# A change to a kernel

A Trainium2 kernel in Tile. Each change is traced through the code before it is run; then its result is given, and at the end why.

## The inputs

From the reference program:

~~~python
kernel_name = 'mk_gnn_preln_d4_gnn_r16_3c1c4b'
~~~

The reference program's inputs, by name, type and shape:

~~~text
x: float32 [3125, 128]
src: int32 [100000]
dst: int32 [100000]
edge_type_16: int32 [100000]
edge_weight: float32 [100000]
L0_gnn_W1: float32 [128, 128]
L0_gnn_a_src1: float32 [4, 32]
L0_gnn_a_dst1: float32 [4, 32]
L0_gnn_b1: float32 [128]
L0_gnn_W2: float32 [128, 128]
L0_gnn_a_src2: float32 [4, 32]
L0_gnn_a_dst2: float32 [4, 32]
L0_gnn_b2: float32 [128]
L1_gnn_weights: float32 [4, 128, 128]
L2_gnn_Wself1: float32 [128, 128]
L2_gnn_Wneigh1: float32 [128, 128]
L2_gnn_b1: float32 [128]
L2_gnn_Wself2: float32 [128, 128]
L2_gnn_Wneigh2: float32 [128, 128]
L2_gnn_b2: float32 [128]
L2_gnn_Wself3: float32 [128, 128]
L2_gnn_Wneigh3: float32 [128, 128]
L2_gnn_b3: float32 [128]
L2_gnn_Wskip1: float32 [128, 128]
L2_gnn_Wskip2: float32 [128, 128]
L2_gnn_g1: float32 [128]
L2_gnn_beta1: float32 [128]
L2_gnn_g2: float32 [128]
L2_gnn_beta2: float32 [128]
L2_gnn_g3: float32 [128]
L2_gnn_beta3: float32 [128]
L2_gnn_a1: float32 []
L2_gnn_a2: float32 []
L2_gnn_a3: float32 []
L3_gnn_edge_emb_W: float32 [16, 32]
L3_gnn_msg_W: float32 [128, 160]
L3_gnn_msg_b: float32 [128]
L3_gnn_upd_W: float32 [128, 128]
L3_gnn_upd_b: float32 [128]
L3_gnn_ln_g: float32 [128]
L3_gnn_ln_b: float32 [128]
~~~

## The kernel

This version passes the check below. Parts that the changes do not touch are left out, as marked.

~~~python
from contextlib import ExitStack
import concourse.bass as bass
import concourse.tile as tile
from concourse import mybir
from concourse._compat import with_exitstack
F32 = mybir.dt.float32
BF16 = mybir.dt.bfloat16
I32 = mybir.dt.int32
U8 = mybir.dt.uint8
FP8 = mybir.dt.float8e4
AF = mybir.ActivationFunctionType
OP = mybir.AluOpType
AX = mybir.AxisListType
PSUM = bass.MemoryType.PSUM
DRAM = bass.MemoryType.DRAM
P = 128
N = 3125
NB = 25
NP = NB * P
TAIL = N - (NB - 1) * P
D = 128
E = 100000
ROWS = -(-E // P)
EP = ROWS * P
NT = 16
ET = 32
HEADS = 4
# ... lines 28 to 35 left out
GB = 5
# ... lines 37 to 40 left out
CAP = [8, 4, 3, 3] + 15 * [2] + 6 * [1]
N_SLOTS = [NB * c + NB * c % 2 for c in CAP]
BASE = [sum(N_SLOTS[:d]) * P for d in range(NB + 1)]
TABLE = BASE[NB] + 9 * NB * P
EC = 896
EPART = -(-E // EC)
EK = EC // P
ENDS = [min(ROWS, int((E * min(1.0, (d + 1) * P / N) ** 0.5 + 720) / P) + 1) for d in range(NB)]
LOW = [0] + [max(0, int((E * (d * P / N) ** 0.5 - 720) / P)) for d in range(1, NB)]
WIDE = 4
FIELDS = 8
ROOM = 32
FIRST = 5
# ... lines 54 to 60 stand in the diff
def row_bcast(ap, width):
    return bass.AP(tensor=ap.tensor, offset=ap.offset, ap=[[0, P], [1, width]])
class Gnn:
    def __init__(self, ctx, tc, a, out):
        self.tc, self.nc, self.a, self.out = tc, tc.nc, a, out
        self.const = ctx.enter_context(tc.tile_pool(name="const", bufs=1))
        self.fence = {}
        self.dram = ctx.enter_context(tc.tile_pool(name="dram", bufs=1, space=DRAM))
    def constants(self):
        nc, k = self.nc, self.const
        jp = k.tile([P, P], I32, name="jp")
        nc.gpsimd.iota(jp, pattern=[[1, P]], base=0, channel_multiplier=-1)
        self.ident = k.tile([P, P], F32, name="ident")
        nc.vector.tensor_scalar(self.ident, jp, 0.0, None, op0=OP.is_equal)
        self.ident16 = k.tile([P, P], BF16, name="ident16")
        nc.vector.tensor_copy(self.ident16, self.ident)
        self.after = k.tile([P, P], F32, name="after")
        nc.vector.tensor_scalar(self.after, jp, 0.0, None, op0=OP.is_gt)
        self.ones = k.tile([P, P], F32, name="ones")
        nc.vector.memset(self.ones, 1.0)
        self.lane = k.tile([P, P], F32, name="lane")
        nc.gpsimd.iota(self.lane, pattern=[[1, P]], base=0, channel_multiplier=0,
                       allow_small_or_imprecise_dtypes=True)
        self.part = k.tile([P, 1], F32, name="part")
        nc.gpsimd.iota(self.part, pattern=[[1, 1]], base=0, channel_multiplier=1,
                       allow_small_or_imprecise_dtypes=True)
        self.real = k.tile([P, 1], F32, name="real")
        nc.vector.tensor_scalar(self.real, self.part, float(TAIL), None, op0=OP.is_lt)
# ... lines 89 to 95 left out
    def clear_tail(self):
        last = self.x[:, NB - 1, :]
        self.nc.vector.tensor_scalar(last, last, self.real, None, op0=OP.mult)
    def to_block(self, pool, out, value):
        nc = self.nc
        whole = pool.tile(list(value.shape), I32, name="whole")
        nc.vector.tensor_copy(whole, value)
        nc.vector.tensor_scalar(whole, whole, 7, None, op0=OP.arith_shift_right)
        nc.vector.tensor_copy(out, whole)
    def scatter_sorted(self, work, psum, rec, key, nb, dst):
# ... lines 106 to 108 left out
        for b in range(nb):
            nc.vector.tensor_scalar(mask[b % 2], key, float(b), None, op0=OP.is_equal, op1=OP.add,
                                    accum_out=tot[:, b : b + 1])
# ... lines 112 to 114 left out
        both = work.tile([P, 2, nb], F32, name="both")
        nc.vector.tensor_copy(both, pre)
        upto = work.tile([P, nb], F32, name="upto")
        nc.vector.tensor_tensor_scan(upto, self.ones[:, :nb], both[:, 1, :], 0.0, op0=OP.mult, op1=OP.add)
        first = work.tile([P, nb], F32, name="first")
        nc.vector.tensor_sub(first, upto, both[:, 1, :])
        nc.vector.scalar_tensor_tensor(first, first, -1.0, both[:, 0, :], op0=OP.add, op1=OP.add)
        pos = work.tile([P, ROWS], F32, name="pos")
        nc.vector.memset(pos, 0.0)
        for b in range(nb):
            m = mask[b % 2]
            nc.vector.tensor_scalar(m, key, float(b), None, op0=OP.is_equal)
# ... lines 127 to 129 left out
            nc.vector.copy_predicated(pos, m.bitcast(I32), rank)
        idx = work.tile([P, ROWS], I32, name="idx")
        nc.vector.tensor_copy(idx, pos)
        self.scatter(dst, [(idx[:, c : c + 1], rec[:, c, :]) for c in range(ROWS)])
    def wait_for(self, ins, other):
        self.tc.add_manual_dep(ins, other.name,
                               mybir.DependencyInfo(mybir.DependencyClass.Sync, mybir.DependencyReason.DATA),
                               reason="rows are in place")
    def read(self, dma, table):
        self.wait_for(dma.ins, self.fence[table.tensor.name])
    def scatter(self, dst, parts, **bounds):
        nc, tc = self.nc, self.tc
        key = dst.tensor.name
        done = []
        for idx, rows in parts:
            st = nc.gpsimd.indirect_dma_start(
                out=dst, out_offset=bass.IndirectOffsetOnAxis(ap=idx, axis=0), in_=rows, in_offset=None, **bounds)
            tc.declare_no_dep(st.ins, group=key, reason="each row has a place of its own")
            tc.add_to_no_dep_group(key, st.ins)
# ... lines 149 to 153 left out
        self.fence[key] = fence.ins
    def sort_edges(self):
        nc, tc, a = self.nc, self.tc, self.a
        self.sorted = self.dram.tile([EP, 4], F32, name="sorted")
        halfway = self.dram.tile([EP, 4], F32, name="halfway")
        counts = self.dram.tile([NB, NB], F32, name="counts")
        with ExitStack() as s:
            work = s.enter_context(tc.tile_pool(name="sort", bufs=1))
            hot = s.enter_context(tc.tile_pool(name="hot", bufs=2))
            psum = s.enter_context(tc.tile_pool(name="sort_ps", bufs=1, space=PSUM))
            rec = work.tile([P, ROWS, 4], F32, name="rec")
            whole = E // ROWS
            rest = E - whole * ROWS
            key_s = work.tile([P, ROWS], F32, name="key_s")
            key_d = work.tile([P, ROWS], F32, name="key_d")
            for f, (name, dt, fill) in enumerate((("src", I32, 0), ("dst", I32, NP),
                                                  ("edge_type_16", I32, 0), ("edge_weight", F32, 0.0))):
                raw = work.tile([P, ROWS], dt, name="raw_" + name)
                nc.vector.memset(raw[:, rest:], fill)
                v = a[name]
                n16 = whole // 16 * 16
                for p0, p1 in ((0, n16), (n16, whole)):
# ... lines 176 to 182 left out
            per = 46
            pairs = psum.tile([NB, NB], F32, name="pairs")
            for c0 in range(0, ROWS, per):
                n = min(per, ROWS - c0)
                oh = [hot.tile([P, per, NB], BF16, name=f"oh{i}") for i in range(2)]
# ... lines 188 to 203 left out
    def slots(self, pool, work, psum, count, nb, n_slots, extra):
# ... lines 205 to 225 left out
        last = work.tile([P, nb], F32, name="last")
# ... lines 227 to 237 left out
        junk = work.tile([P, nb], F32, name="junk")
        for g in range(groups):
            at = slice(g, g + 1)
            nc.vector.tensor_scalar(junk, s_end, slot[:, at], None, op0=OP.is_le, op1=OP.add,
                                    accum_out=bucket[:, at])
# ... lines 243 to 255 left out
        ps = psum.tile([P, P], F32, name="spread_ps")
# ... lines 257 to 259 left out
        ps = psum.tile([P, P], F32, name="spread_ps")
        self.nc.tensor.transpose(ps, block, self.ident)
        self.nc.scalar.copy(out, ps)
    def slot_records(self, hot, row, g):
        r = hot.tile([P, P * 4], F32, name="records")
        self.read(self.nc.gpsimd.indirect_dma_start(
            out=r, out_offset=None, in_=self.sorted.rearrange("(r e) f -> r (e f)", e=P),
            in_offset=bass.IndirectOffsetOnAxis(ap=row[:, g : g + 1], axis=0)), self.sorted)
        return r.rearrange("p (e f) -> p e f", f=4)
    def plan_slots(self):
# ... lines 270 to 273 left out
        self.w_of = k.tile([P, g1 * P], F32, name="w_of")
# ... lines 275 to 281 left out
        with ExitStack() as s:
            work = s.enter_context(tc.tile_pool(name="plan", bufs=1))
            hot = s.enter_context(tc.tile_pool(name="plan2", bufs=2))
            psum = s.enter_context(tc.tile_pool(name="plan_ps", bufs=4, space=PSUM))
            db = work.tile([P, NB, NB], F32, name="db")
# ... lines 287 to 315 left out
        with ExitStack() as s:
            work = s.enter_context(tc.tile_pool(name="plan3", bufs=1))
            hot = s.enter_context(tc.tile_pool(name="plan4", bufs=2))
# ... lines 319 to 321 left out
            db = work.tile([P, NB], F32, name="db3")
# ... lines 323 to 340 left out
    def build_graph(self):
        nc, tc = self.nc, self.tc
        self.graph = self.dram.tile([NP * NB, 2 * P], F32, name="graph")
        per = 8
        with ExitStack() as s:
            hot = s.enter_context(tc.tile_pool(name="build", bufs=3))
# ... lines 347 to 350 left out
            def parts(prev):
                for k0 in range(0, SLOTS, per):
                    oh_s = hot.tile([P, per, P], F32, name="oh_s")
                    nc.vector.tensor_tensor(oh_s, bc(self.src_of[:, k0 : k0 + per, None], [P, per, P]),
                                            bc(self.lane[:, None, :], [P, per, P]), op=OP.is_equal)
                    oh_d = hot.tile([P, per, P], F32, name="oh_d")
                    nc.vector.tensor_tensor(oh_d, bc(self.dst_of[:, k0 : k0 + per, None], [P, per, P]),
                                            bc(self.lane[:, None, :], [P, per, P]), op=OP.is_equal)
                    oh_w = hot.tile([P, per, P], F32, name="oh_w")
# ... lines 360 to 364 left out
                            ps = psum.tile([P, 2, 2 * P], F32, name="ps")
# ... lines 366 to 374 left out
        one, row = 2 * P, NB * 2 * P
# ... lines 376 to 406 left out
    def copy(self, i, out, in_):
        if i % 2:
            self.nc.vector.tensor_copy(out, in_)
        else:
            self.nc.scalar.copy(out, in_)
# ... lines 412 to 442 left out
        ps = psum.tile([P, len(CH), 512], F32, name="ps_sum")
# ... lines 444 to 451 left out
    def survey_graph(self):
# ... lines 453 to 456 left out
        with ExitStack() as s:
            one = s.enter_context(tc.tile_pool(name="survey", bufs=1))
            stream = s.enter_context(tc.tile_pool(name="survey_g", bufs=3))
# ... lines 460 to 488 left out
    def attention(self, x, out, suffix):
        nc, tc = self.nc, self.tc
        G = NB * HEADS
        with ExitStack() as s:
# ... lines 493 to 497 left out
            bias = self.load(one, f"L0_gnn_b{suffix}", [P, 1], lambda v: v[:, None])
# ... lines 499 to 513 left out
            with ExitStack() as s2:
                tmp = s2.enter_context(tc.tile_pool(name="gat_max", bufs=1))
                stream = s2.enter_context(tc.tile_pool(name="gat_linked", bufs=3))
                psum = s2.enter_context(tc.tile_pool(name="gat_max_ps", bufs=3, space=PSUM))
                least = tmp.tile([P, HEADS], F32, name="least")
                rows = [tmp.tile([P, NP], F32, name=f"rows{i}") for i in range(HEADS)]
# ... lines 520 to 524 left out
                for b in range(NB):
                    m = stream.tile([P, NP], U8, name="m8")
                    nc.sync.dma_start(m, self.linked[b])
                    for i in range(HEADS):
                        junk = stream.tile([P, NP], BF16, name="junk", bufs=2)
                        nc.vector.tensor_tensor_reduce(junk, m, rows[i], 1.0, 0.0, op0=OP.mult, op1=OP.max,
                                                       accum_out=most[:, b, i : i + 1])
# ... lines 532 to 541 left out
            with ExitStack() as s2:
                tmp = s2.enter_context(tc.tile_pool(name="gat_w", bufs=1))
                stream = s2.enter_context(tc.tile_pool(name="gat_g", bufs=3))
# ... lines 545 to 590 left out
    def layer1(self):
        nc, tc = self.nc, self.tc
        with ExitStack() as s:
            one = s.enter_context(tc.tile_pool(name="l1", bufs=1))
            stream = s.enter_context(tc.tile_pool(name="l1_g", bufs=3))
# ... lines 596 to 616 left out
            for k in range(1, KL):
# ... lines 618 to 621 left out
                nc.vector.scalar_tensor_tensor(square, new, 1.0, v[k - 1], op0=OP.mult, op1=OP.mult,
                                               accum_out=alpha)
# ... lines 624 to 639 left out
    def layer2(self):
        nc, tc = self.nc, self.tc
        with ExitStack() as s:
            one = s.enter_context(tc.tile_pool(name="l2", bufs=1))
            stream = s.enter_context(tc.tile_pool(name="l2_g", bufs=3))
# ... lines 645 to 652 left out
            def sage(out, yT, i):
                wts = [self.load(one, f"L2_gnn_{m}{i}", [D, D]) for m in ("Wself", "Wneigh")]
                bias, gain, shift = (self.load_row(one, f"L2_gnn_{m}{i}") for m in ("b", "g", "beta"))
# ... lines 656 to 687 left out
    def layer3(self):
        nc, tc = self.nc, self.tc
        table = self.dram.tile([NB, P, NT, D], F32, name="messages")
        sums = self.dram.tile([SLOTS3, P, D], F32, name="sums")
        per = 8
        with ExitStack() as s:
# ... lines 694 to 698 left out
            with ExitStack() as s2:
                tmp = s2.enter_context(tc.tile_pool(name="l3_w", bufs=1))
                rows = s2.enter_context(tc.tile_pool(name="l3_rows", bufs=3))
# ... lines 702 to 711 left out
                for out, w, n, m in ((msgT, msg[:, :D], D, D), (updT, upd, D, D), (typeT, msg[:, D:], ET, D),
                                     (embT, emb, ET, NT)):
                    ps = psum.tile([P, 4, P], F32, name="ps4")
                    nc.tensor.transpose(ps[:n, 0, :m], w, self.ident[:m, :m])
# ... lines 716 to 723 left out
                def keep(q, n, ps):
                    for j in range(n):
                        r = rows.tile([P, NT, D], F32, name="r")
                        nc.vector.tensor_tensor(r, of_type, bc(ps[:, j, None, :], [P, NT, D]), op=OP.add)
                        nc.scalar.activation(r, r, AF.Relu)
                        nc.sync.dma_start(table[q + j], r)
                self.project(psum, [(hT, msgT)], keep)
            with ExitStack() as s2:
                hot = s2.enter_context(tc.tile_pool(name="l3_hot", bufs=3))
# ... lines 733 to 736 left out
                for k0 in range(0, SLOTS3, per):
                    oh = hot.tile([P, per, P], F32, name="oh3")
                    nc.vector.tensor_tensor(oh, bc(self.dst3_of[:, k0 : k0 + per, None], [P, per, P]),
                                            bc(self.lane[:, None, :], [P, per, P]), op=OP.is_equal)
                    m = hot.tile([P, per, D], F32, name="m3")
                    acc = acc_pool.tile([P, per, D], F32, name="acc3")
                    for j in range(per):
                        k = k0 + j
                        nc.gpsimd.indirect_dma_start(
                            out=m[:, j, :], out_offset=None, in_=table.rearrange("b p t f -> (b p t) f"),
                            in_offset=bass.IndirectOffsetOnAxis(ap=self.from3_of[:, k : k + 1], axis=0))
                        if j % 4 == 0:
                            ps = psum.tile([P, 4, D], F32, name="ps3")
                        nc.tensor.matmul(ps[:, j % 4, :], lhsT=oh[:, j, :], rhs=m[:, j, :], start=True, stop=True)
# ... lines 751 to 753 left out
                    nc.sync.dma_start(sums[k0 : k0 + per].rearrange("k p f -> p k f"), acc)
            with ExitStack() as s2:
# ... lines 756 to 758 left out
                for b in range(NB):
                    nc.gpsimd.indirect_dma_start(
                        out=agg[:, b, :], out_offset=None, in_=sums.rearrange("k p f -> (k p) f"),
                        in_offset=bass.IndirectOffsetOnAxis(ap=self.last3[:, b : b + 1], axis=0))
# ... lines 763 to 776 left out
class FastGnn(Gnn):
    def constants(self):
# ... lines 779 to 782 left out
        self.wide_dl = self.const.tile([P, sum(N_SLOTS[:WIDE])], BF16, name="wide_dl")
    def load_x(self):
        pass
    def split3(self, out, of, rest, engine=None):
        nc = self.nc
        engine = engine or nc.gpsimd
        hi, mid, lo = out
        nc.scalar.copy(hi, of)
        engine.tensor_tensor(rest, of, hi, op=OP.subtract)
        nc.scalar.copy(mid, rest)
# ... lines 793 to 799 stand in the diff
        n_pair = (NB + 1) // 2
        A = EPART
        with ExitStack() as s:
            work = s.enter_context(tc.tile_pool(name="place", bufs=1))
            hot = s.enter_context(tc.tile_pool(name="place_hot", bufs=3))
# ... lines 805 to 811 stand in the diff
            raw = {}
            loads = (("dst", I32, NP, 0, nc.sync), ("src", I32, 0, 0, nc.scalar), ("edge_weight", F32, 0.0, 0, nc.sync),
                     ("edge_type_16", I32, 0, 0, nc.scalar), ("dst_next", I32, NP, 1, nc.sync))
            for name, dt, fill, skip, queue in loads:
                raw[name] = t = tile("raw_" + name, dt)
                nc.gpsimd.memset(t[:, rest - skip :], fill)
# ... lines 818 to 829 stand in the diff
            whole_of = lambda name, of, op, n: V.tensor_scalar(name, of, n, None, op0=op)
            db_i, sb_i, pair_i = tile("db_i", I32), tile("sb_i", I32), tile("pair_i", I32)
            whole_of(db_i, raw["dst"], OP.arith_shift_right, 7)
            whole_of(sb_i, raw["src"], OP.arith_shift_right, 7)
            whole_of(pair_i, raw["src"], OP.arith_shift_right, 8)
            odd_i = tile("odd_i", I32)
            whole_of(odd_i, sb_i, OP.bitwise_and, 1)
            db, sb, pair, unit = tile("db"), tile("sb"), tile("pair"), tile("unit")
            V.tensor_copy(db, db_i)
            V.tensor_copy(pair, pair_i)
# ... lines 840 to 842 left out
            V.tensor_tensor(same[:, 1:], db[:, 1:], db[:, : EC - 1], op=OP.is_equal)
            ending = tile("ending")
            V.tensor_scalar(ending, db, db[:, EC - 1 :], None, op0=OP.is_equal)
            V.scalar_tensor_tensor(ending, pair, 1.0, ending, op0=OP.add, op1=OP.mult)
            tail = work.tile([A, n_pair], F32, name="tail")
            for b in range(n_pair):
                junk = hot.tile([A, EC], F32, name="mask")
                V.scalar_tensor_tensor(junk, ending, float(b + 1), unit, op0=OP.is_equal, op1=OP.mult,
                                       accum_out=tail[:, b : b + 1])
            row = psum.tile([P, P], F32, name="ps_small")
            nc.tensor.transpose(row[:, :A], bc(db[:, :1], [A, P]), self.ident[:A, :A])
            before = work.tile([A, A], F32, name="before")
            V.scalar_tensor_tensor(before, row[:A, :A], db[:, EC - 1 :], self.after[:A, :A], op0=OP.is_equal, op1=OP.mult)
            ps = psum.tile([P, P], F32, name="ps_small")
            nc.tensor.matmul(ps[:A, :n_pair], lhsT=before, rhs=tail, start=True, stop=True)
            carry = work.tile([A, n_pair], F32, name="carry")
            V.tensor_copy(carry, ps[:A, :n_pair])
            nc.scalar.copy(sb, sb_i)
            cap, base, step = tile("cap"), tile("base"), tile("step")
            V.tensor_scalar(cap, db, 24.0, 8.0, op0=OP.is_gt, op1=OP.mult)
            V.tensor_scalar(cap, cap, 1.0, None, op0=OP.add)
            V.tensor_scalar(base, db, float(N_SLOTS[-1]), None, op0=OP.mult)
            for d in range(NB - 1):
                for _ in range(CAP[d] - CAP[d + 1]):
                    V.scalar_tensor_tensor(cap, db, d + 0.5, cap, op0=OP.is_lt, op1=OP.add)
                more = N_SLOTS[d] - N_SLOTS[d + 1]
                if more:
                    V.tensor_scalar(step, db, d + 1.0, float(more), op0=OP.min, op1=OP.mult)
# ... lines 871 to 873 left out
            left, wrong = tile("left"), work.tile([A, 2], F32, name="wrong")
            d0, d1 = tile("d0"), tile("d1")
            nc.scalar.copy(d0, raw["dst"])
            nc.scalar.copy(d1, raw["dst_next"])
            V.scalar_tensor_tensor(left, d0, 0.0, d1, op0=OP.add, op1=OP.is_gt, accum_out=wrong[:, :1])
            rank = tile("rank")
            V.memset(rank, 1.0)
            for b in range(n_pair):
                mask = hot.tile([A, EC], F32, name="mask")
                V.scalar_tensor_tensor(mask, pair, float(b), unit, op0=OP.is_equal, op1=OP.mult)
                run = hot.tile([A, EC], F32, name="run")
                V.tensor_tensor_scan(run, same, mask, carry[:, b : b + 1], op0=OP.mult, op1=OP.add)
                V.copy_predicated(rank, mask.bitcast(I32), run)
            r_i, hi_i = tile("r_i", I32), tile("hi_i", I32)
# ... lines 888 to 896 left out
            lane, level = tile("lane_f"), tile("level_f")
            V.tensor_copy(lane, r_i)
            V.tensor_copy(level, hi_i)
            V.tensor_add(level, level, base)
            V.scalar_tensor_tensor(lane, level, float(P), lane, op0=OP.mult, op1=OP.add)
            V.tensor_scalar(lane, lane, float(TABLE - 1), 0.0, op0=OP.min, op1=OP.max)
            V.scalar_tensor_tensor(left, cap, -float(P), r, op0=OP.mult, op1=OP.add)
            V.tensor_scalar(left, left, 0.0, None, op0=OP.is_ge, op1=OP.add, accum_out=wrong[:, 1:])
            ps = psum.tile([P, P], F32, name="ps_small")
            nc.tensor.matmul(ps[:, :2], lhsT=self.ones[:A], rhs=wrong, start=True, stop=True)
            V.tensor_reduce(self.bad[:, 2:3], ps[:, :2], axis=AX.X, op=OP.add)
            V.copy_predicated(lane, bc(self.bad[:A, 2:3].bitcast(I32), [A, EC]), number)
            idx = placed.tile([P, EK, A], I32, name="idx")
            for q, n in ((0, 4), (4, EK - 4)):
                ps = psum2.tile([P, 4, A], F32, name="ps_idx")
                for j in range(n):
# ... lines 913 to 922 stand in the diff
                nc.scalar.copy(t, of_i)
                fields.append((f, t))
            t_type = tile("field_type", BF16)
            nc.scalar.copy(t_type, raw["edge_type_16"])
            fields.append((TYPE, t_type))
            for f, t in fields:
                ps = psum2.tile([P, EK, A], BF16, name="ps_rec")
                for j in range(EK):
                    nc.tensor.transpose(ps[:, j, :], t[:, j * P : (j + 1) * P], self.ident16[:A, :A])
                nc.scalar.copy(rec_of[:, :, :, f], ps)
            key = self.table.tensor.name
            self.placed = {}
            for c in ORDER:
# ... lines 936 to 942 stand in the diff
            sums = work.tile([A, NB], F32, name="sums")
            for d in range(NB):
                V.tensor_scalar(left, db, d + 0.5, None, op0=OP.is_lt, op1=OP.add, accum_out=sums[:, d : d + 1])
            ps = psum.tile([P, P], F32, name="ps_small")
            nc.tensor.matmul(ps[:, :NB], lhsT=self.ones[:A], rhs=sums, start=True, stop=True)
            upto = work.tile([P, NB], F32, name="upto")
            V.tensor_copy(upto, ps[:, :NB])
            beyond = work.tile([P, 2, NB], F32, name="beyond")
            V.memset(beyond, 0.0)
            for d in range(NB):
# ... lines 953 to 958 left out
            nc.scalar.copy(s0, raw["src"])
            for to, dt, of in ((self.src_of, I32, s0), (self.dst_of, F32, d0)):
                out = work.tile([P, A, EK], dt, name="in_order")
                for q, n in ((0, 4), (4, EK - 4)):
                    ps = psum2.tile([P, 4, A], F32, name="ps_idx")
                    for j in range(n):
                        nc.tensor.transpose(ps[:, j, :], of[:, (q + j) * P : (q + j + 1) * P], self.ident[:A, :A])
                    nc.scalar.copy(out.rearrange("p a k -> p k a")[:, q : q + n], ps[:, :n])
                nc.sync.dma_start(to, out)
    def open_build(self, s, counts):
        nc, tc = self.nc, self.tc
        self.counts = counts.tile([P, NB, NP], FP8, name="counts8")
        self.weights = self.dram.tile([NB, P, NP], F32, name="weights")
        self.wide = self.dram.tile([2, sum(N_SLOTS[:WIDE]) * P], BF16, name="wide")
        one = self.b_one = s.enter_context(tc.tile_pool(name="build", bufs=1))
        self.b_slots = s.enter_context(tc.tile_pool(name="build_s", bufs=1))
        self.b_hot = s.enter_context(tc.tile_pool(name="build_hot", bufs=2))
        self.b_out = s.enter_context(tc.tile_pool(name="build_out", bufs=3))
        self.b_ps = s.enter_context(tc.tile_pool(name="build_ps", bufs=2, space=PSUM))
        self.b_keys = s.enter_context(tc.tile_pool(name="build_keys", bufs=1, space=PSUM))
        self.lane16 = one.tile([P, P, 2], BF16, name="lane16")
# ... lines 980 to 987 stand in the diff
        cap = CAP[db]
        n_slots = N_SLOTS[db]
# ... lines 990 to 1006 stand in the diff
                    nc.scalar.copy(rowed[:rows, i], r[:rows, :, f])
                    nc.scalar.dma_start(self.wide[i, (at + a * rows) * P : (at + (a + 1) * rows) * P].rearrange(
                        "(s e) -> s e", e=P), rowed[:rows, i])
        if db < WIDE:
            nc.scalar.copy(self.wide_dl[:, at : at + n_slots], keys[:, DL, :n_slots])
        for x0 in range(0, n_slots, BATCH):
# ... lines 1013 to 1025 stand in the diff
                    break
                i, j = divmod(sb, 2)
                if j == c == 0:
                    ps = self.b_ps.tile([P, 2, 2, P], F32, name="ps_cw")
                if c == 0 and sb % 4 == 0:
                    w_out = self.b_out.tile([P, 4, P], F32, name="w_out")
                of = (slice(None), x // 2, slice(None), x % 2)
# ... lines 1033 to 1041 stand in the diff
                    nc.scalar.copy(w_out[:, q % 4 : q % 4 + n], ps[:, 1, :n])
                    if sb % 4 == 3 or sb == NB - 1:
# ... lines 1044 to 1051 stand in the diff
        nc, V = self.nc, self.nc.vector
        each = lambda v: bc(v[:, :n, None], [P, n, D])
        mean = pool.tile([P, GB], F32, name="mean")
        V.tensor_reduce(mean[:, :n], x, axis=AX.X, op=OP.add)
        V.tensor_scalar(mean[:, :n], mean[:, :n], 1.0 / D, None, op0=OP.mult)
        V.tensor_tensor(y, x, each(mean), op=OP.subtract)
        square = pool.tile([P, GB, D], F32, name="square")[:, :n]
        nc.scalar.activation(square, y, AF.Square)
        rstd = pool.tile([P, GB], F32, name="rstd")
        V.tensor_reduce(rstd[:, :n], square, axis=AX.X, op=OP.add)
# ... lines 1062 to 1064 left out
        V.tensor_tensor(y, y, each(rstd), op=OP.mult)
    def open_attention(self, one):
# ... lines 1067 to 1069 left out
        self.parts = one.tile([P, NB, HEADS, 3, F2], BF16, name="parts")
        self.wx = [one.tile([D, D + 2 * HEADS], F32, name=f"wx{i}") for i in range(2)]
        self.gat_bias = [self.load_row(one, f"L0_gnn_b{i + 1}") for i in range(2)]
    def attention_weights(self, tmp, suffix):
# ... lines 1074 to 1076 left out
        nc.scalar.copy(wx[:, :D], w)
        prod = tmp.tile([P, HEADS, HC], F32, name="prod")
        for i, name in enumerate(("src", "dst")):
# ... lines 1080 to 1082 left out
    def project_nodes(self, tmp, psum, suffix, g):
        nc = self.nc
        yT = tmp.tile([P, GB, P], F32, name="gat_xT")
        for q, n in ((0, 4), (4, 1)):
            ps = psum.tile([P, 4, P], F32, name="ps4")
            for j in range(n):
                nc.tensor.transpose(ps[:, j, :], self.x[:, g * GB + q + j, :], self.ident)
            nc.scalar.copy(yT[:, q : q + n], ps[:, :n])
        for q, n in ((0, 3), (3, 2)):
# ... lines 1092 to 1096 left out
            nc.scalar.copy(self.x[:, b : b + n], ps[:, :n, :D])
    def attention_factors(self, tmp, psum, suffix):
# ... lines 1099 to 1105 left out
        ps = psum.tile([P, 4, P], F32, name="ps4")[:, 0]
        nc.tensor.transpose(ps[: 2 * HEADS], ends.rearrange("p i h -> p (i h)"), self.ident)
        ends_of = tmp.tile([2 * HEADS, 1], F32, name="ends_of")
        nc.vector.tensor_reduce(ends_of, ps[: 2 * HEADS], axis=AX.X, op=OP.max)
        ps = psum.tile([P, 4, P], F32, name="ps4")[:, 0]
        nc.tensor.matmul(ps[:, : 2 * HEADS], lhsT=bc(ends_of, [2 * HEADS, P]),
                         rhs=self.ident[: 2 * HEADS, : 2 * HEADS], start=True, stop=True)
        nc.vector.tensor_copy(ends, ps[:, : 2 * HEADS])
        at = slice(suffix * HEADS, (suffix + 1) * HEADS)
# ... lines 1115 to 1132 left out
    def source_parts(self, tmp, g):
        nc = self.nc
        at = slice(g * GB, (g + 1) * GB)
        heads = lambda v: v.rearrange("p b (h c) -> p b h c", h=HEADS)
        r = tmp.tile([P, GB, HEADS, F2], F32, name="r")
        for i in range(2):
# ... lines 1139 to 1142 left out
            nc.scalar.copy(r[:, :, :, lo + HC], f)
        rest = tmp.tile([P, GB, HEADS, F2], F32, name="rest")
        self.split3([self.parts[:, at, :, i] for i in range(3)], r, rest, nc.vector)
    def attend(self, suffix, a, b, pools):
        nc = self.nc
        V = nc.vector
        stream, done, u_tile, acc_tile, row_of, most = pools
        n = b - a
        at, cols = slice(a, b), slice(a * P, b * P)
        parts, minus = self.parts, self.gat_small[3]
        u = done.tile([P, most, HEADS, F1], F32, name="u")[:, :n]
        acc = done.tile([P, most, HEADS, F2], F32, name="acc")[:, :n]
        for q in range(n):
            wide = u_tile()
            for sb in range(NB):
                nc.tensor.matmul(wide[:, : HEADS * 3 * F1], lhsT=self.counts[:, sb, (a + q) * P : (a + q + 1) * P],
                                 rhs=parts[:, sb, :, :, F1:], start=(sb == 0), stop=(sb == NB - 1))
            V.tensor_reduce(u[:, q], wide[:, : HEADS * 3 * F1].rearrange("p (h s f) -> p h f s", h=HEADS, s=3),
                            axis=AX.X, op=OP.add)
        for i in range(HEADS):
            row = row_of(lambda j: bc(self.sd[:, a + j, 1, i : i + 1], [P, P]), n)
            ps = acc_tile()
            for sb in range(NB):
                over = stream.tile([P, most * P], BF16, name="over")
                V.scalar_tensor_tensor(over[:, : n * P], row, minus[:, sb, i : i + 1], self.counts[:, sb, cols],
# ... lines 1168 to 1175 left out
        of = lambda i, m: bc(factor[:, at, i, :, None], [P, n, HEADS, m])
        V.tensor_tensor(u, u, acc[:, :, :, F1:], op=OP.subtract)
        V.tensor_tensor(u, u, of(3, F1), op=OP.mult)
        first = acc[:, :, :, :F1]
        V.tensor_tensor(first, first, of(2, F1), op=OP.mult)
        V.tensor_tensor(u, u, first, op=OP.add)
        V.tensor_tensor(first[:, :, :, :HC], heads(y), of(4, HC), op=OP.mult)
        nc.scalar.copy(first[:, :, :, HC], factor[:, at, 4])
        V.tensor_tensor(u, u, first, op=OP.add)
# ... lines 1185 to 1190 left out
    def graph_and_layer0(self, counts):
        nc, tc = self.nc, self.tc
        with ExitStack() as s:
            one = s.enter_context(tc.tile_pool(name="l0", bufs=1))
            self.open_attention(one)
            with ExitStack() as s2:
                tmp = s2.enter_context(tc.tile_pool(name="gat_h", bufs=1))
                two = s2.enter_context(tc.tile_pool(name="gat_r", bufs=2))
# ... lines 1199 to 1210 left out
            with ExitStack() as s2:
                stream = s2.enter_context(tc.tile_pool(name="gat_c", bufs=4))
# ... lines 1213 to 1230 left out
                with ExitStack() as s3:
                    tmp = s3.enter_context(tc.tile_pool(name="gat_h", bufs=1))
                    two = s3.enter_context(tc.tile_pool(name="gat_r", bufs=2))
# ... lines 1234 to 1239 left out
            with ExitStack() as s2:
                before = s2.enter_context(tc.tile_pool(name="l0_x", bufs=1))
                stream = s2.enter_context(tc.tile_pool(name="gat_c", bufs=8))
                rows = s2.enter_context(tc.tile_pool(name="gat_d", bufs=2))
# ... lines 1244 to 1246 left out
                x0 = before.tile([P, NB, D], F32, name="x0")
# ... lines 1248 to 1267 left out
    def layer1(self):
        nc, tc = self.nc, self.tc
        with ExitStack() as s:
# ... lines 1271 to 1292 left out
            stream = s.enter_context(tc.tile_pool(name="l1_g", bufs=3))
            for k in range(1, KL):
# ... lines 1295 to 1299 left out
                nc.vector.scalar_tensor_tensor(square, new, 1.0, v[k - 1], op0=OP.mult, op1=OP.mult,
                                               accum_out=alpha)
# ... lines 1302 to 1317 left out
    def layer2(self):
        nc, tc = self.nc, self.tc
        last = 3 * D
        with ExitStack() as s:
# ... lines 1322 to 1327 left out
            parts = one.tile([P, NB, last + 1], BF16, name="l2_parts")
# ... lines 1329 to 1331 left out
            rows = {}
# ... lines 1333 to 1340 left out
            def prepare(g, i):
# ... lines 1342 to 1364 left out
                rest = tmp.tile([P, GB, D], F32, name="rest")
                self.split3([parts[:, at, k * D : (k + 1) * D] for k in range(3)], z, rest)
            def finish(g, i):
                at = slice(g * GB, (g + 1) * GB)
                t = own[:, at]
                wide = lambda row: bc(row[:, None, :], [P, GB, D])
# ... lines 1371 to 1419 left out
    def layer3(self):
        nc, tc = self.nc, self.tc
        V = nc.vector
        pre = self.dram.tile([NP, D], F32, name="pre")
        PIECE = 16
        with ExitStack() as s:
# ... lines 1426 to 1441 left out
            with ExitStack() as s2:
                tmp = s2.enter_context(tc.tile_pool(name="l3_w", bufs=1))
                two = s2.enter_context(tc.tile_pool(name="l3_two", bufs=2))
# ... lines 1445 to 1464 left out
                whole, rest = (tmp.tile([3 * ET, D], F32, name=m) for m in ("whole_t", "rest_t"))
                V.tensor_tensor(whole, ps[: 3 * ET, 0, :], msg_b[: 3 * ET], op=OP.add)
                parts = [tmp.tile([3 * ET, D], BF16, name=f"type_part{i}") for i in range(3)]
# ... lines 1468 to 1470 left out
                for g in range(GN):
# ... lines 1472 to 1486 left out
                    rest = two.tile([P, GB, D], F32, name="rest")
# ... lines 1488 to 1490 left out
            hot = s.enter_context(tc.tile_pool(name="l3_hot", bufs=3))
            line = s.enter_context(tc.tile_pool(name="l3_line", bufs=2))
            psum = s.enter_context(tc.tile_pool(name="l3_ps2", bufs=2, space=PSUM))
            ps_one = s.enter_context(tc.tile_pool(name="l3_ps1", bufs=1, space=PSUM))
            keys = ps_one.tile([P, 512], F32, name="keys")
# ... lines 1496 to 1504 left out
            def leave(a, b):
# ... lines 1506 to 1511 left out
                whole = min(b, NB - 1)
# ... lines 1513 to 1522 left out
            def products():
                for d in range(WIDE):
                    at = sum(N_SLOTS[:d])
                    n_slots = CAP[d] * NB
                    of = keys[:, 200 * (d % 2) :][:, :n_slots]
                    nc.scalar.copy(of, self.wide_dl[:, at : at + n_slots])
                    agg = ps_one.tile([P, D], F32, name="agg_wide")
                    for x0 in range(0, n_slots, PIECE):
# ... lines 1531 to 1538 left out
                        for y0 in range(0, n, 4):
                            k = min(4, n - y0)
                            oh = hot.tile([P, 4, P], F32, name="oh_wide")
# ... lines 1542 to 1557 left out
            def fetches():
                agg, of = {}, {}
                left = list(range(WIDE, NB))
                gone = WIDE
                for c0 in range(LOW[WIDE], ROWS, PIECE):
                    n = min(PIECE, ROWS - c0)
                    typ = type_hot(self.types[:, c0 * P : (c0 + n) * P], n)
                    for y0 in range(0, n, 4):
# ... lines 1566 to 1568 left out
                        for j in range(k):
                            nc.gpsimd.indirect_dma_start(
                                out=m[:, j, :], out_offset=None, in_=pre,
                                in_offset=bass.IndirectOffsetOnAxis(ap=src_of[:, a + j : a + j + 1], axis=0))
# ... lines 1573 to 1608 left out
        whole = pool.tile([1, 1], I32, name="whole")
# ... lines 1610 to 1612 left out
            one = pool.tile([1, 1], F32, name="one")
            nc.vector.tensor_scalar(one, ps[:1], 0.5, None, op0=OP.is_gt)
            nc.vector.tensor_copy(whole, one)
        return nc.values_load(whole, min_val=0, max_val=1)
# ... lines 1617 to 1623 left out
            with tc.tile_pool(name="placed", bufs=1) as placed:
                g.place_edges(placed)
                counts = keep.enter_context(tc.tile_pool(name="counts", bufs=1, side="right"))
# ... lines 1627 to 1635 left out
            with tc.tile_pool(name="slots", bufs=1) as g.slot_pool:
# ... lines 1637 to 1674 left out
~~~

## The check

Each version is built for the chip and then run in the instruction-level simulator with its race detector on. The run must end, and the outputs must be finite and agree with the reference within bounds. A version can fail by a data race, a semaphore race, a deadlock, NaN or inf, wrong values, a read of memory that it has not written, or a refusal by the build. The simulator fills memory that was never written with NaN and refuses most reads of bytes that still belong to an earlier tile. Tile gives a tile its slot at its first write; tiles of one tag take their slots in the order in which the code first writes them, while other ready work may be reordered; a deadlock over slots is found when the kernel is built.

## Change 1, to the kernel above

~~~diff
--- before.py
+++ after.py
@@ -54,7 +54,7 @@
 ORDER = list(range(LOW[FIRST], ROWS)) + list(range(LOW[FIRST]))
 GROUPS = [(q, q + 4) for q in range(FIRST, NB, 4)] + [(0, 3), (3, 5)]
 BATCH = 8
-SL, DL, WT, TYPE = 0, 1, 2, 5
+SL, DL, WT, TYPE = 0, 1, 2, 4
 CB = [(q, min(4, NB - q)) for q in range(0, NB, 4)]
 def bc(ap, shape):
     return ap.to_broadcast(shape)
@@ -793,7 +793,7 @@
         engine.tensor_tensor(lo, rest, mid, op=OP.subtract)
     def place_edges(self, placed):
         nc, tc, a = self.nc, self.tc, self.a
-        self.table = self.dram.tile([TABLE, ROOM], BF16, name="table")
+        self.table = self.dram.tile([TABLE, ROOM // 2], I32, name="table")
         self.types = self.dram.tile([1, EPART * EC], BF16, name="types")
         self.src_of = self.dram.tile([P, EPART, EK], I32, name="src_of")
         self.dst_of = self.dram.tile([P, EPART, EK], F32, name="dst_of")
@@ -805,7 +805,9 @@
             psum = s.enter_context(tc.tile_pool(name="place_ps", bufs=1, space=PSUM))
             psum2 = s.enter_context(tc.tile_pool(name="place_ps2", bufs=2, space=PSUM))
             tile = lambda name, dt=F32: work.tile([A, EC], dt, name=name)
-            rec = placed.tile([P, EK * A * FIELDS + ROOM - FIELDS], BF16, name="rec")
+            words = placed.tile([P, (EK * A * FIELDS + ROOM - FIELDS) // 2], I32, name="rec")
+            rec = words.bitcast(BF16)
+            rec_w = words[:, : EK * A * FIELDS // 2].bitcast(F32).rearrange("p (k a f) -> p k a f", k=EK, f=FIELDS // 2)
             rec_of = rec[:, : EK * A * FIELDS].rearrange("p (k a f) -> p k a f", k=EK, f=FIELDS)
             whole = E // EC
             rest = E - whole * EC
@@ -818,12 +820,12 @@
                 v = a[name[:3] if skip else name]
                 queue.dma_start(t[:whole, :], v[skip : skip + whole * EC].rearrange("(p c) -> p c", c=EC))
                 queue.dma_start(t[whole:, : rest - skip], v[whole * EC + skip :][None, :])
-            nc.gpsimd.memset(rec, 0.0)
+            nc.gpsimd.memset(words, 0)
             per = BASE[NB] // P
             none = work.tile([P, 14 * ROOM], BF16, name="none")
             nc.gpsimd.memset(none, -1.0)
             nc.sync.dma_start(self.table[: BASE[NB]].rearrange("(p i r) f -> p i (r f)", p=P, r=14),
-                              bc(none[:, None, :], [P, per // 14, 14 * ROOM]))
+                              bc(none.bitcast(I32)[:, None, :], [P, per // 14, 14 * ROOM // 2]))
             number = tile("number")
             nc.gpsimd.iota(number, pattern=[[1, EC]], base=0, channel_multiplier=EC, allow_small_or_imprecise_dtypes=True)
             V = nc.vector
@@ -913,10 +915,13 @@
                     nc.tensor.transpose(ps[:, j, :], lane[:, (q + j) * P : (q + j + 1) * P], self.ident[:A, :A])
                 V.tensor_copy(idx[:, q : q + n], ps[:, :n])
             w = raw["edge_weight"]
-            parts = [tile(f"w16_{i}", BF16) for i in range(3)]
-            self.split3(parts, w, tile("rest"), V)
+            for q, n in ((0, 4), (4, EK - 4)):
+                ps = psum2.tile([P, 4, A], F32, name="ps_idx")
+                for j in range(n):
+                    nc.tensor.transpose(ps[:, j, :], w[:, (q + j) * P : (q + j + 1) * P], self.ident[:A, :A])
+                nc.scalar.copy(rec_w[:, q : q + n, :, WT // 2], ps[:, :n])
             of_i = tile("of_i", I32)
-            fields = [(WT + i, p) for i, p in enumerate(parts)]
+            fields = []
             for f, name in ((SL, "src"), (DL, "dst")):
                 t = tile(f"field{f}", BF16)
                 whole_of(of_i, raw[name], OP.bitwise_and, 127)
@@ -936,7 +941,7 @@
                 p, k = divmod(c, EK)
                 st = nc.gpsimd.indirect_dma_start(
                     out=self.table, out_offset=bass.IndirectOffsetOnAxis(ap=idx[:, k, p : p + 1], axis=0),
-                    in_=rec[:, (k * A + p) * FIELDS :][:, :ROOM], in_offset=None)
+                    in_=words[:, (k * A + p) * FIELDS // 2 :][:, : ROOM // 2], in_offset=None)
                 tc.declare_no_dep(st.ins, group=key, reason="each row has a place of its own")
                 tc.add_to_no_dep_group(key, st.ins)
                 self.placed[c] = st.ins
@@ -980,8 +985,8 @@
         nc.vector.tensor_copy(self.lane16, bc(self.lane[:, :, None], [P, P, 2]))
         self.minus_most = one.tile([P, 1], F32, name="minus_most")
         nc.vector.memset(self.minus_most, -MOST)
-        self.above = one.tile([P, NB], F32, name="above")
-        self.junk = one.tile([P, NB, P], FP8, name="junk")
+        self.above = one.tile([P, NB * 5], F32, name="above")
+        self.junk = one.tile([P, 5, P], FP8, name="junk")
     def build_block(self, db):
         nc, tc = self.nc, self.tc
         lane = self.lane16
@@ -990,17 +995,22 @@
         halves = -(-n_slots // P)
         rows = n_slots // halves
         need = [self.placed[c] for c in range(LOW[db], ENDS[db])]
-        keys = self.b_keys.tile([P, WT + 3, N_SLOTS[0]], BF16, name="keys")
+        both = self.b_keys.tile([P, 2, N_SLOTS[0]], F32, name="keys")
+        keys = both[:, 0].bitcast(BF16).rearrange("p (f x) -> p f x", f=2)
+        w_of = both[:, 1]
         at = sum(N_SLOTS[:db])
         for a in range(halves):
-            r = self.b_slots.tile([P, P, ROOM], BF16, name="slots")
-            ld = nc.sync.dma_start(r[:rows], self.table[BASE[db] + a * rows * P :][: rows * P].rearrange(
+            whole = self.b_slots.tile([P, P, ROOM // 2], I32, name="slots")
+            r = whole.rearrange("p e f -> p (e f)").bitcast(BF16).rearrange("p (e f) -> p e f", f=ROOM)
+            ld = nc.sync.dma_start(whole[:rows], self.table[BASE[db] + a * rows * P :][: rows * P].rearrange(
                 "(s e) f -> s e f", e=P))
             for ins in need:
                 self.wait_for(ld.ins, ins)
             tc.declare_no_dep(ld.ins, group=self.table.tensor.name, keep=need, reason="its edges are in these")
-            for f in range(WT + 3):
-                nc.tensor.transpose(keys[:, f, a * rows : (a + 1) * rows], r[:rows, :, f], self.ident16[:rows, :rows])
+            part = slice(a * rows, (a + 1) * rows)
+            for f in (SL, DL):
+                nc.tensor.transpose(keys[:, f, part], r[:rows, :, f], self.ident16[:rows, :rows])
+            nc.tensor.transpose(w_of[:, part], whole.bitcast(F32)[:rows, :, WT // 2], self.ident[:rows, :rows])
             if db < WIDE:
                 rowed = self.b_one.tile([P, 2, P], BF16, name="rowed")
                 for i, f in enumerate((SL, TYPE)):
@@ -1013,13 +1023,14 @@
             k = min(BATCH, n_slots - x0)
             h = k // 2
             wide = [P, h, P, 2]
-            key = lambda f: bc(keys[:, f, x0 : x0 + 2 * h].rearrange("p (a b) -> p a b", b=2)[:, :, None, :], wide)
+            key = lambda v: bc(v[:, x0 : x0 + 2 * h].rearrange("p (a b) -> p a b", b=2)[:, :, None, :], wide)
             oh_s, oh_d = (self.b_hot.tile([P, BATCH // 2, P, 2], BF16, name=m) for m in ("oh_s", "oh_d"))
-            oh_w = self.b_hot.tile([P, 3, BATCH // 2, P, 2], BF16, name="oh_w")
+            oh_w, oh_d32 = (self.b_hot.tile([P, BATCH, P], F32, name=m) for m in ("oh_w", "oh_d32"))
+            paired = lambda t: t.rearrange("p (a b) n -> p a n b", b=2)[:, :h]
             for oh, f in ((oh_s, SL), (oh_d, DL)):
-                nc.vector.tensor_tensor(oh[:, :h], bc(lane[:, None], wide), key(f), op=OP.is_equal)
-            for t in range(3):
-                nc.vector.tensor_tensor(oh_w[:, t, :h], oh_s[:, :h], key(WT + t), op=OP.mult)
+                nc.vector.tensor_tensor(oh[:, :h], bc(lane[:, None], wide), key(keys[:, f]), op=OP.is_equal)
+            nc.vector.tensor_tensor(paired(oh_w), oh_s[:, :h], key(w_of), op=OP.mult)
+            nc.scalar.copy(paired(oh_d32), oh_d[:, :h])
             for x in range(k):
                 sb, c = divmod(x0 + x, cap)
                 if sb == NB:
@@ -1033,9 +1044,8 @@
                 last = c == cap - 1
                 nc.tensor.matmul(ps[:, 0, j, :], lhsT=oh_s[of], rhs=oh_d[of], start=(j == c == 0), stop=last,
                                  skip_group_check=True)
-                for t in range(3):
-                    nc.tensor.matmul(ps[:, 1, j, :], lhsT=oh_d[of], rhs=oh_w[:, t][of], start=False,
-                                     stop=(last and t == 2), skip_group_check=True)
+                nc.tensor.matmul(ps[:, 1, j, :], lhsT=oh_d32[:, x, :], rhs=oh_w[:, x, :], start=False, stop=last,
+                                 skip_group_check=True)
                 if last and (j == 1 or sb == NB - 1):
                     q, n = 2 * i, j + 1
                     nc.scalar.copy(self.counts[:, q : q + n, db * P : (db + 1) * P], ps[:, 0, :n], saturate=True)
@@ -1044,8 +1054,9 @@
                         b = sb // 4 * 4
                         nc.scalar.dma_start(self.weights[db, :, b * P : (sb + 1) * P].rearrange("p (b s) -> p b s", s=P),
                                             w_out[:, : sb + 1 - b])
-        nc.scalar.activation(self.junk, self.counts[:, :, db * P : (db + 1) * P], AF.Relu, bias=self.minus_most,
-                             accum_out=self.above[:, db : db + 1], saturate=False)
+        for q in range(0, NB, 5):
+            nc.scalar.activation(self.junk, self.counts[:, q : q + 5, db * P : (db + 1) * P], AF.Relu, bias=self.minus_most,
+                                 accum_out=self.above[:, db * 5 + q // 5 : db * 5 + q // 5 + 1], saturate=False)
     def load_graph(self, dst, b, weights=False):
         self.nc.sync.dma_start(dst.rearrange("p b s -> p (b s)"), self.weights[b])
     def normal(self, pool, y, x, n):
~~~

### Trace

1. Hunks in order.
 - `TYPE` goes from 5 to 4.
 - `self.table` becomes `[TABLE, 16]` I32, still 64 bytes a row.
 - `rec` becomes the I32 tile `words`, with views `rec` (BF16), `rec_w` (F32) and `rec_of`.
 - The memset of `rec` now writes `words` as integers, and the prefill DMA uses `none.bitcast(I32)`.
 - The three `w16_` tiles and the tile `rest` go. The weight is transposed in F32 through `ps_idx`.
 - The scatter source is `words`, in words.
 - `above` becomes `[P, 125]` and `junk` `[P, 5, P]`.
 - The PSUM tile `keys` becomes `both` `[P, 2, 200]` F32. The `slots` tile becomes I32. Fields `SL` and `DL` are transposed as BF16 and the weight as F32.
 - `oh_w` becomes F32 and `oh_d32` is new. One F32 weight matmul replaces three BF16 ones.
 - The survey activation runs five times per block.

2. Record layout. `FIELDS` = 8 BF16 = 16 bytes = 4 words. Word 0 holds SL and DL, word 1 (`WT // 2`) covers halves 2 and 3, and word 2 holds TYPE in its low half (half 4). Does TYPE overlap the weight? Half 4 is outside halves 2 and 3, so the fields are disjoint. Half 5 and word 3 keep the zeros of `nc.gpsimd.memset(words, 0)`.

3. Sizes of `words`. A = EPART = ceil(100000/896) = 112 and EK = 7. 7*112*8 + 24 = 6296 halves = 3148 words. `rec_w` takes 3136 words = 7*112*4. Scatter offsets `(k * A + p) * FIELDS // 2` run 0, 4, ..., with a middle one at k=3, p=56 of 392*4 = 1568. The last is 782*4 = 3128, and 3128+16 = 3144, within the tile's 3148. The tail is written by the memset.

4. Prefill. The slot total is 200+100+76+76+15*50+6*26 = 1358, and 1358/14 = 97. The destination view is `[128, 97, 14*16]`. The source is 448 halves = 224 words, broadcast 97 times. Shapes match. An unused slot's weight word is 0xBF80BF80, a finite value near -1.002. Its SL is -1, so `oh_s` is zero there and `oh_w` is zero times a finite number. No NaN arises from unused slots.

5. Weight transposes. `w[:, (q + j) * P : ...]` is [112, 128] F32, the identity is F32 [112,112], and `ps[:, j, :]` is [128,112] F32. The `ps_idx` tile is 4*112*4 = 1792 bytes, one bank, on an existing tag of `psum2`. q runs 0 with n=4, then 4 with n=3, so columns reach 7*128 = 896. `nc.scalar.copy(rec_w[:, q : q + n, :, WT // 2], ps[:, :n])` has shape [128, n, 112] on both sides. The ScalarE read of PSUM and F32 write to SBUF are legal. Slots of `ps_idx` are first written in code order: idx twice, weight twice, then the later in-order copies. Each is released by its copy, which waits on nothing later.

6. Can a scatter read a record before its fields arrive? The writes go through views of the same tile `words`, and the scatters come after them in program order. The memset precedes them in the same way. Tile tracks accesses to the tile's bytes. The removed `fields` entries for WT..WT+2 have their only replacement in `rec_w`, which fills word 1 for every k and a. `raw["edge_weight"]` is loaded by DMA with its padding memset first, as printed.

7. Reading in `build_block`. `whole[:rows]` is [rows, 128, 16] I32, matching the table view. The waits on `need` and the no-dep declaration remain, now on the DMA into `whole`. `r` is the BF16 view with f = 32. For db=0: halves 2, rows 100, and 2*100 = 200 columns. The other blocks have rows 100, 76, 50 and 26.

8. PSUM keys. `both` is 2*200*4 = 1600 bytes, one bank against 2000 before. `keys` is 400 halves in the first 800 bytes, and `w_of` is bytes 800 to 1600. Do BF16 transposes spill? The Trainium skill's PSUM page says 2-byte transposes write pairs as words, and are right for even runs starting on 4 bytes. Starts are 0, 200, 400 and 600 bytes and the counts (100, 76, 50, 26) are all even, so nothing spills into `w_of`. Bits cleared by a later transpose in the bank do not alter data, and nothing accumulates there.

9. F32 transpose operand: `whole.bitcast(F32)[:rows, :, 1]` is [rows, 128] with step 64 bytes. The output is [128, rows] F32, and in, identity and out share a dtype. It is finite by step 4.

10. One-hots. `key(w_of)` gives [P, h, 128, 2] from PSUM and `oh_s` is in SBUF, so only one PSUM tensor input is used. `paired(oh_w)` maps (a, n, b) to row 2a+b. For x=0 that is `oh_s[:, 0, :, 0]` and row 0; for x=5 it is a=2, b=1, row 5; for x=7 it is a=3, b=1, row 7. This agrees with `of = (..., x // 2, ..., x % 2)`. Last batches: 200 gives k=8, 100 and 76 give 4, 50 and 26 give 2. All are even, so h covers every x used, and no unwritten row of `oh_w` or `oh_d32` is read. The patterns have three free dimensions.

11. Matmul. `lhsT=oh_d32[:, x, :]` and `rhs=oh_w[:, x, :]` are both F32, so ps[:,1,j] is [dst, src] as before. The `ps` tile is 2*2*128*4 = 2048 bytes, one bank. The count matmul with `start=(j == c == 0)` precedes and clears the whole bank's bits. The first weight matmul then overwrites, and later ones add. At j=1 there is no clear, and columns of j=1 have clear bits from the j=0 start. `stop=last` marks the last matmul of the group. Weight precision is F32 throughout.

12. Survey. q takes 0, 5, 10, 15, 20. The columns are db*5 to db*5+4, with last 124 of 125. Each column is written once, and the input [P,5,128] equals `junk`. The lines that read `above` are left out; a reader of the whole tile would see all columns written.

13. Space. `oh_w` was 3*4*128*2*2 = 6144 bytes. Now two tiles of 4096 make 8192, so +2048 times two buffers = +4096. `junk` goes 3200 to 640 (-2560) and `above` 100 to 500 (+400). The net is about +1936 bytes per partition during the build. `place` loses 3*1792 + 3584 bytes. The whole total cannot be formed, as many tiles are left out.

14. Engines. `nc.scalar.copy(paired(oh_d32), oh_d[:, :h])` is a cross-engine read of `oh_d`. Its release waits on both this copy and the count matmuls, which depend on nothing in the next batch. No wait cycle forms.

15. Weighing. No printed line yields a fault. The riskiest new access is the F32 weight key beside the BF16 keys in one bank; it is closed by the even counts and the 800-byte split of `both`. What remains is about 2 KiB of extra SBUF and the hidden reader of `above`. The forecast is that the version should pass.

Verdict before the run: it passes the check (chance of passing: 80 in 100).

### Result

The version passed the check. It also gave the right result on a Trainium2 chip.

## Why change 1 passed

A near version produced NaN or inf:

~~~text
NonfiniteError: rec_103 has 1 nan elements, 0.0244140625%
~~~

From that version to this one (the hunks that bear on the fault; one other is left out):

~~~diff
--- before.py
+++ after.py
@@ -794,5 +794,5 @@
     def place_edges(self, placed):
         nc, tc, a = self.nc, self.tc, self.a
-        self.table = self.dram.tile([TABLE, ROOM], BF16, name="table")
+        self.table = self.dram.tile([TABLE, ROOM // 2], I32, name="table")
         self.types = self.dram.tile([1, EPART * EC], BF16, name="types")
         self.src_of = self.dram.tile([P, EPART, EK], I32, name="src_of")
@@ -806,6 +806,7 @@
             psum2 = s.enter_context(tc.tile_pool(name="place_ps2", bufs=2, space=PSUM))
             tile = lambda name, dt=F32: work.tile([A, EC], dt, name=name)
-            rec = placed.tile([P, EK * A * FIELDS + ROOM - FIELDS], BF16, name="rec")
-            rec_w = rec[:, : EK * A * FIELDS].bitcast(F32).rearrange("p (k a f) -> p k a f", k=EK, f=FIELDS // 2)
+            words = placed.tile([P, (EK * A * FIELDS + ROOM - FIELDS) // 2], I32, name="rec")
+            rec = words.bitcast(BF16)
+            rec_w = words[:, : EK * A * FIELDS // 2].bitcast(F32).rearrange("p (k a f) -> p k a f", k=EK, f=FIELDS // 2)
             rec_of = rec[:, : EK * A * FIELDS].rearrange("p (k a f) -> p k a f", k=EK, f=FIELDS)
             whole = E // EC
@@ -941,5 +942,5 @@
                 st = nc.gpsimd.indirect_dma_start(
                     out=self.table, out_offset=bass.IndirectOffsetOnAxis(ap=idx[:, k, p : p + 1], axis=0),
-                    in_=rec[:, (k * A + p) * FIELDS :][:, :ROOM], in_offset=None)
+                    in_=words[:, (k * A + p) * FIELDS // 2 :][:, : ROOM // 2], in_offset=None)
                 tc.declare_no_dep(st.ins, group=key, reason="each row has a place of its own")
                 tc.add_to_no_dep_group(key, st.ins)
@@ -1000,6 +1001,7 @@
         at = sum(N_SLOTS[:db])
         for a in range(halves):
-            r = self.b_slots.tile([P, P, ROOM], BF16, name="slots")
-            ld = nc.sync.dma_start(r[:rows], self.table[BASE[db] + a * rows * P :][: rows * P].rearrange(
+            whole = self.b_slots.tile([P, P, ROOM // 2], I32, name="slots")
+            r = whole.rearrange("p e f -> p (e f)").bitcast(BF16).rearrange("p (e f) -> p e f", f=ROOM)
+            ld = nc.sync.dma_start(whole[:rows], self.table[BASE[db] + a * rows * P :][: rows * P].rearrange(
                 "(s e) f -> s e f", e=P))
             for ins in need:
@@ -1009,6 +1011,5 @@
             for f in (SL, DL):
                 nc.tensor.transpose(keys[:, f, part], r[:rows, :, f], self.ident16[:rows, :rows])
-            nc.tensor.transpose(w_of[:, part], r.rearrange("p e f -> p (e f)").bitcast(F32).rearrange(
-                "p (e f) -> p e f", f=ROOM // 2)[:rows, :, WT // 2], self.ident[:rows, :rows])
+            nc.tensor.transpose(w_of[:, part], whole.bitcast(F32)[:rows, :, WT // 2], self.ident[:rows, :rows])
             if db < WIDE:
                 rowed = self.b_one.tile([P, 2, P], BF16, name="rowed")
~~~

The easiest place to break is the scatter of finished records. Each record now holds a whole F32 weight, put there by `nc.scalar.copy(rec_w[:, q : q + n, :, WT // 2], ps[:, :n])`. Read as BF16, its low half is arbitrary mantissa bits, and such bits can form a BF16 NaN although the weight is finite.

The near version moved those bytes with `in_=rec[:, (k * A + p) * FIELDS :][:, :ROOM]` into a BF16 table. The message reports 1 NaN at 0.0244140625%, which is 1 of 4096, and 128 * 32 = 4096 is exactly that source's size. So the scatter is the likely reader; the message names only `rec_103`.

Here `words` and `self.table` are I32, and the scatter takes `in_=words[:, (k * A + p) * FIELDS // 2 :][:, : ROOM // 2]`. An integer has no NaN. The reload lands in the I32 tile `whole`. From there only `SL`, `DL` and `TYPE` (halves 0, 1 and 4) are read as BF16, while halves 2 and 3 are read through `whole.bitcast(F32)`.

The deciding rule, that the simulator refuses NaN by the operand's dtype even in a copy, comes from the message. The near version on a chip was not run.

The trace in hindsight. The forecast was right. The trace never asked whether the low half of a weight is a NaN when a DMA carries it as BF16. Step 3 recounted the scatter's words and step 7 the I32 reload, but only for size and shape. Steps 2 and 9 do show that the fields are disjoint and the weight is read as F32.

Step 4 is false in "a finite value near -1.002": 0xBF80BF80 has mantissa bits 49024, and 49024 / 8388608 = 0.00584, so the value is about -1.0058. It is still finite.

Step 9 leans on step 4, which covers unused slots only. Steps 12 and 13 left the reader of `above` and the space total open; the pass settles both for this check.

To carry over. When F32 values are packed into a record of 16-bit floats, check the dtype of every DMA and engine operand that spans their halves: under this checker the record is safe when it travels as integers, with float views used only on the fields of that type.
